# A change to a kernel

A Trainium2 kernel in raw Bass. Each change is traced through the code before it is run; then its result is given, and at the end why.

## The inputs

The reference program's inputs, by name, type and shape:

~~~text
x: float32 [64, 64, 288]
cond_1152: float32 [64, 288]
L0_cond_w_qkv: float32 [288, 864]
L0_cond_b_qkv: float32 [864]
L0_cond_w_proj: float32 [288, 288]
L0_cond_b_proj: float32 [288]
L0_cond_w_fc1: float32 [288, 1152]
L0_cond_b_fc1: float32 [1152]
L0_cond_w_fc2: float32 [1152, 288]
L0_cond_b_fc2: float32 [288]
L0_cond_w_ada: float32 [288, 1728]
L0_cond_b_ada: float32 [1728]
L1_cond_w_adaln: float32 [288, 1728]
L1_cond_b_adaln: float32 [1728]
L1_cond_w_qkv: float32 [288, 864]
L1_cond_b_qkv: float32 [864]
L1_cond_w_proj: float32 [288, 288]
L1_cond_b_proj: float32 [288]
L1_cond_w_gate: float32 [288, 4]
L1_cond_w1: float32 [4, 288, 1152]
L1_cond_b1: float32 [4, 1152]
L1_cond_w2: float32 [4, 1152, 288]
L1_cond_b2: float32 [4, 288]
~~~

## The kernel

This version passes the check below. Parts that the changes do not touch are left out, as marked.

~~~python
import concourse.bass as bass
from concourse import mybir
from contextlib import ExitStack
F32 = mybir.dt.float32
F32R = mybir.dt.float32r
I32 = mybir.dt.int32
ALU = mybir.AluOpType
ACT = mybir.ActivationFunctionType
AX = mybir.AxisListType
P = 128
NSEQ, SEQ, D = 64, 64, 288
HEADS = 16
HD = D // HEADS
HID = 4 * D
EXPERTS = 4
TOKENS = NSEQ * SEQ
TILES = TOKENS // P
BLK = 2 * P
NB = TOKENS // BLK
MCH = HID // P
EPS = 1e-6
LAYERS = 2
TAIL = D - 2 * P
MB = 4 * P
LARGE, SMALLB = 13, 9
# ... lines 26 to 28 left out
NBLK = LARGE + SMALLB
ENTRY = [x for k in range(8) for x in (LARGE + k, k)] + list(range(8, LARGE)) + [LARGE + 8]
# ... lines 31 to 35 left out
H0 = EXPERTS + 2
PAYLOAD = H0 + D
# ... lines 38 to 42 left out
BANK_HEADS = 512 // SEQ
PAIRS = [(0, 0, P), (1, 1, P), (0, 2, P), (1, 3, P), (2, 0, P), (3, 1, P), (4, 4, 3 * TAIL)]
# ... lines 45 to 50 stand in the diff
UP_BYTES, DN_BYTES = 4 * UP_COLS, 4 * DN_COLS
PIECES = 2 * EXPERTS + 1
# ... lines 53 to 55 left out
def build(nc, x, cond, w_qkv, b_qkv, w_proj, b_proj, w_up, b_up, w_down, b_down, w_ada, b_ada,
          w_gate, out):
    ctx = ExitStack()
    with ctx:
        def sb(name, shape, dt=F32):
            return ctx.enter_context(nc.sbuf_tensor(name, shape, dt))
        def sem(name):
            return ctx.enter_context(nc.semaphore(name))
        X = sb("X", [P, TILES, D])
        hs = [sb(f"hs{i}", [P, 5, MB], F32R) for i in range(2)]
        htok = sb("htok", [P, 8, PAYLOAD])
# ... lines 67 to 85 left out
        earlier = sb("earlier", [P, P])
        ones = sb("ones", [P, P])
        below = sb("below", [P, EXPERTS, EXPERTS])
        rank_of = sb("rank_of", [P, 2, EXPERTS])
        region = sb("region", [P, EXPERTS])
        ids = sb("ids", [P, TILES, 2])
        beats = sb("beats", [P, 4, EXPERTS, EXPERTS])
        beats2 = sb("beats2", [P, 4, EXPERTS, EXPERTS])
        rankv = sb("rankv", [P, 4, EXPERTS])
        choice = [sb(f"choice{i}", [P, 2, 4, EXPERTS]) for i in range(2)]
        sel = [sb(f"sel{i}", [P, 4, EXPERTS]) for i in range(2)]
        acc = [sb(f"acc{i}", [P, EXPERTS]) for i in range(2)]
        accd = sb("accd", [P, EXPERTS])
        place = sb("place", [P, 4, EXPERTS])
        where = sb("where", [P, 2, 4, EXPERTS])
        posf = sb("posf", [P, 2, 4])
        pos = sb("pos", [P, 2, TILES], I32)
# ... lines 103 to 113 left out
        bounds = sb("bounds", [P, NBLK, 3])
# ... lines 115 to 117 left out
        reached = sb("reached", [P, NBLK, 5])
        eidx = sb("eidx", [P, NBLK])
# ... lines 120 to 133 stand in the diff
        class Region:
            def __init__(self, at):
# ... lines 136 to 204 left out
        total = nc.dram_tensor("total", (TOKENS + MB, D), F32).ap()
# ... lines 206 to 209 left out
        scores = ctx.enter_context(nc.psum_tensor("scores", [P, 1024], F32))
        probT_ps = ctx.enter_context(nc.psum_tensor("probT_ps", [P, 1024], F32))
        gemm = [ctx.enter_context(nc.psum_tensor(f"gemm{i}", [P, 512], F32)) for i in range(2)]
        tbank = [ctx.enter_context(nc.psum_tensor(f"tbank{i}", [P, 512], F32)) for i in range(2)]
        logits_ps = [probT_ps[:, 512 * t + 3 * P:512 * t + 3 * P + EXPERTS] for t in range(2)]
        prefix_ps, count_ps = scores[:, 512:512 + 4 * EXPERTS], scores[:, 544:544 + EXPERTS]
        up_ps = [scores[:, 0:MB], scores[:, MB:2 * MB]]
        down_ps = [probT_ps[:, 0:D], probT_ps[:, 512:512 + D], gemm[0][:, 0:D], gemm[1][:, 0:D]]
# ... lines 218 to 227 left out
        put = [sem(f"put{i}") for i in range(4)]
        blank_done, blank_out, total_out = map(sem, ("blank_done", "blank_out", "total_out"))
        const_done, route_const, silu_done, silu_mm, silu_sb = map(sem, (
# ... lines 231 to 237 left out
        ln_xc, ln_x, ln_T, ln_c, ln_h = map(sem, ("ln_xc", "ln_x", "ln_T", "ln_c", "ln_h"))
        h_hi, h_lo, ht_mm, ht_sb, ids_done = map(sem, ("h_hi", "h_lo", "ht_mm", "ht_sb", "ids_done"))
        qk_mm, qk_sb, v_mm, v_sb = map(sem, (
            "qk_mm", "qk_sb", "v_mm", "v_sb"))
        s_row, s_mm, s_max, s_sub, s_exp = map(sem, ("s_row", "s_mm", "s_max", "s_sub", "s_exp"))
        pt_mm, pt_sb, pv_mm, o_rec, o_norm = map(sem, (
# ... lines 244 to 251 stand in the diff
                mm = pe.matmul(dst, stationary(a, rows), moving(b, rows),
                               start=(n == 0), stop=(n == len(PAIRS) - 1))
            return mm
# ... lines 255 to 386 left out
        def route_constants(pool):
            def triangle(out_ap, pattern, start, across):
                pool.affine_select(out=out_ap, in_=out_ap, compare_op=ALU.is_ge, fill=0.0,
                                   base=start, pattern=pattern, channel_multiplier=across).then_inc(route_const, 1)
            def ramp(n, out_ap, pattern, start, across=0):
                pool.wait_ge(route_const, n)
                pool.iota(out_ap, pattern, base=start, channel_multiplier=across,
                          allow_small_or_imprecise_dtypes=True).then_inc(route_const, 1)
            pool.memset(earlier[:, :], 1.0).then_inc(route_const, 1)
            pool.memset(below[:, :, :], 1.0).then_inc(route_const, 1)
            pool.memset(etri[:, :, :], 1.0).then_inc(route_const, 1)
            pool.memset(ends[:, 0:1], 0.0).then_inc(route_const, 1)
# ... lines 399 to 405 stand in the diff
            triangle(below[:, :, :], [[1, EXPERTS], [-1, EXPERTS]], -1, 0)
# ... lines 407 to 409 left out
            ramp(n + 1, region[:, :], [[STRIDE, EXPERTS]], 0)
# ... lines 411 to 434 left out
        def start_tensor(pe):
            pe.wait_ge(const_done, 4)
            pe.wait_ge(silu_done, 1)
            for s, (c0, c1) in enumerate(((0, P), (P, 2 * P), (2 * P, D))):
                mm = pe.transpose(scores[0:c1 - c0, s * NSEQ:(s + 1) * NSEQ], scond[:, c0:c1], ident[0:NSEQ, 0:NSEQ])
# ... lines 440 to 458 left out
        def ge(eng, s, value):
            if value > 0:
                eng.wait_ge(s, value)
# ... lines 462 to 481 left out
        def attention(l):
            L = NB * l
            def steps(body, after={}):
                for s in range(NB + DEPTH[l]):
# ... lines 486 to 488 left out
            def at(s, k):
# ... lines 490 to 506 stand in the diff
                    if l == 0:
# ... lines 508 to 590 left out
                def _(pool):
# ... lines 592 to 595 left out
                        pool.tensor_copy(dst, src).then_inc(w2_done, 1)
# ... lines 597 to 607 stand in the diff
                            for k in range(2):
# ... lines 609 to 633 stand in the diff
                @block.scalar
# ... lines 635 to 730 left out
                def _(dve):
# ... lines 732 to 784 left out
                    def ln2(b):
# ... lines 786 to 795 left out
                        for t in range(2):
                            dve.wait_ge(ln_c, 2 * L + 2 * b + t + 1)
                            row = row_tile(b, t)[:, H0:PAYLOAD]
                            dve.scalar_tensor_tensor(out=row, in0=row, scalar=rstd[1][:, t:t + 1], in1=modf_bc[:, t, 0:D],
                                                     op0=ALU.mult, op1=ALU.add).then_inc(ln_h, 1)
                    linked = [0]
                    def link(op):
                        op.then_inc(route, 1)
# ... lines 804 to 838 stand in the diff
                            op.then_inc(table_step, 1)
                            done[0] += 1
                            dve.wait_ge(table_step, done[0])
                        cnt, counts = count_ps, [P, EXPERTS, 8]
                        large, small = slice(0, LARGE), slice(LARGE, NBLK)
                        link2(dve.tensor_tensor(more[:, :, :], cnt.unsqueeze(2).to_broadcast(counts),
                                                steps_of[:, 0, :].unsqueeze(1).to_broadcast(counts), ALU.is_ge))
# ... lines 846 to 857 left out
                        link2(dve.tensor_reduce(out=sends[:, :], in_=pre[:, :, :], axis=AX.X, op=ALU.add))
                        link2(dve.tensor_copy(bounds[:, large, :], ends[:, 1:EXPERTS].unsqueeze(1).to_broadcast([P, LARGE, 3])))
                        link2(dve.tensor_copy(bounds[:, small, :], sends[:, 0:3].unsqueeze(1).to_broadcast([P, SMALLB, 3])))
                        link2(dve.tensor_tensor(reached[:, :, 1:4], jidx[:, :].unsqueeze(2).to_broadcast([P, NBLK, 3]),
                                                bounds[:, :, :], ALU.is_ge))
                        link2(dve.tensor_reduce(out=eidx[:, :], in_=reached[:, :, 1:4], axis=AX.X, op=ALU.add))
# ... lines 864 to 870 stand in the diff
                                                       op0=ALU.mult, op1=ALU.add))
                        link2(dve.scalar_tensor_tensor(out=kidx[:, :], in0=eidx[:, :], scalar=float(STRIDE // UNIT), in1=kidx[:, :],
                                                       op0=ALU.mult, op1=ALU.add))
                        link2(dve.tensor_tensor(unused[:, :], jidx[:, small], sends[:, 3:4].to_broadcast([P, SMALLB]), ALU.is_ge))
                        link2(dve.scalar_tensor_tensor(out=kidx[:, small], in0=unused[:, :], scalar=float(EXPERTS * STRIDE // UNIT), in1=kidx[:, small],
# ... lines 876 to 882 stand in the diff
                            if l == 0 and b == 0 and t == 0:
# ... lines 884 to 887 left out
                            dve.reciprocal(rden[t][:, :], res[:, :, HD]).then_inc(o_rec, 1)
# ... lines 889 to 892 left out
                    def body(s):
# ... lines 894 to 905 left out
                        if l and gate is not None:
                            for t in range(2):
                                dve.wait_ge(lg_mm, 2 * gate + t + 1)
                                dve.tensor_copy(row_tile(gate, t)[:, 0:EXPERTS], logits_ps[t]).then_inc(lg_sb, 1)
                        attn_low(s, 0)
                        attn_low(s, 1)
                        norm_low(s, 0)
# ... lines 913 to 920 stand in the diff
                        b = at(s, ST_PV)
                        if b is not None:
                            dve.wait_ge(gate_in[b % 2], 32 * (NB // 2 * l + b // 2 + 1))
                            for t in range(2):
                                ge(dve, x_attn, 2 * L + 2 * (b - 1) + t + 1)
                                dve.wait_ge(pj_mm, 2 * L + 2 * b + t + 1)
                                dve.tensor_tensor(y[:, t, :], tbank[t][:, 0:D], gate_bc[:, 2 * (b % 2) + t, :], ALU.mult).then_inc(y_gate, 1)
# ... lines 928 to 953 left out
                def _(pe):
# ... lines 955 to 971 left out
                    def score(s, t):
# ... lines 973 to 976 left out
                        for n, (c, part) in enumerate(((0, 0), (1, 0), (0, 1), (1, 1))):
                            place = 2 * c + part
# ... lines 979 to 985 left out
                            for g in range(HEADS // HG):
                                h = place * (HEADS // HG) + g
                                for half in range(2):
                                    js = slice((2 * t + half) * SEQ, (2 * t + half + 1) * SEQ)
                                    mm = pe.matmul(scores[half * SEQ:(half + 1) * SEQ, h * SEQ:(h + 1) * SEQ],
# ... lines 991 to 999 left out
                    def prob_transposes(s, t):
# ... lines 1001 to 1004 left out
                        pairs = prob[t][:, :, :].rearrange("p h k -> p (h k)")
                        for c in range(2):
                            ge(pe, pt_sb, 4 * L + 4 * b + 2 * t + c - 1)
                            if t == 0:
                                free(s - 1, c)
                            for q in range(4):
                                n = 4 * c + q
# ... lines 1012 to 1033 stand in the diff
                        if n < 2:
                            pe.wait_ge(v_sb, 8 * L + 8 * b + 4 * n + 4)
# ... lines 1036 to 1039 left out
                        mm = seven(pe, gemm[n % 2][:, 0:BLK], lambda s, r: wqk[0:r, s, col:col + P],
# ... lines 1041 to 1050 left out
                    def weighted_values(s, t):
                        b = at(s, ST_PV)
                        if b is not None:
# ... lines 1054 to 1057 left out
                            for n in range(HEADS // 2):
                                for half in range(2):
                                    mm = pe.matmul(tbank[t][half * SEQ:(half + 1) * SEQ, n * 2 * VW:(n + 1) * 2 * VW],
# ... lines 1061 to 1140 left out
        z_bias = [sem(f"z_bias{l}") for l in range(LAYERS)]
# ... lines 1142 to 1146 left out
        zgate_in, x_mlp = map(sem, ("zgate_in", "x_mlp"))
        p_in = [[sem(f"p_in{i}{h}") for h in range(2)] for i in range(2)]
        p_out = [[sem(f"p_out{i}{h}") for h in range(2)] for i in range(2)]
# ... lines 1150 to 1157 stand in the diff
                         up_d[one, :, :].rearrange("o p n -> p (o n)")).then_inc(upw_in[i], 16)
            sp.dma_start(up[i][0:3 * TAIL, 4, :].bitcast(F32),
                         upt_d[one, :, :].rearrange("o p n -> p (o n)")).then_inc(upw_in[i], 16)
            sp.dma_start(bup[i][:, :], bup_d[one, :, :].rearrange("o p n -> p (o n)")).then_inc(upw_in[i], 16)
        def load_slot_dn(sp, i, e):
            sp.dma_start(dn[i][:, :].bitcast(F32),
                         dn_d[bass.ds(e, 1), :, :].rearrange("o p n -> p (o n)")).then_inc(dnw_in[i], 16)
# ... lines 1165 to 1175 left out
            return 12 * ((p + 1) // 2) + 5 * (p // 2) + ((2 if is_up(p) else 1) * min(c, 6 if is_up(p) else 5))
        def mlp(l):
# ... lines 1178 to 1183 stand in the diff
            def piece_of(n):
                if l or n < piece_at(0):
# ... lines 1186 to 1188 left out
            with nc.Block() as block:
                @block.sync
                def _(sp):
# ... lines 1192 to 1269 left out
                    else:
                        sp.wait_ge(total_out, 16 * NB)
# ... lines 1272 to 1278 stand in the diff
                            e = sp.value_load(table[0:1, 1, j:j + 1], min_val=0, max_val=EXPERTS - 1)
                            if b >= 2:
                                sp.wait_ge(m_lo[l], 3 * (b - 1))
                                sp.wait_ge(idx_done, b - 1)
                                sp.wait_ge(cw_in, b - 1)
# ... lines 1284 to 1293 left out
                        for q in range(4):
                            rs = slice(q * TOKENS // 4, (q + 1) * TOKENS // 4)
                            sp.dma_start(out[rs, :], total[rs, :]).then_inc(out_done, 16)
                        sp.wait_ge(out_done, 64)
                        sp.wait_ge(add_done, 16 * to[nblk])
                @block.gpsimd
                def _(pool):
                    if l == 0:
                        for b in range(nblk):
                            for t in range(4):
# ... lines 1304 to 1344 stand in the diff
                def _(act):
                    act.activation(warm[:, 1:2], mhalf[:, 1:2], ACT.Gelu_apprx_tanh)
                    def rows_hi(b, k):
                        i, cols = b % 2, tiles[b] * P
                        if k == 0:
                            ge(act, f1_mm[l], MCH * (b - 1))
# ... lines 1351 to 1386 left out
                def _(dve):
# ... lines 1388 to 1395 left out
                    def split_lo(p, c):
                        dve.wait_ge(p_hi, split_steps(p, c + 1))
                        if is_up(p):
                            cs = slice(c * HID // 6, (c + 1) * HID // 6)
                            dve.tensor_tensor(up[1][:, 2:4, cs], upraw[1][:, 2:4, cs], up[1][:, 0:2, cs].bitcast(F32),
                                              ALU.subtract).then_inc(p_lo, 1)
                            low = up[1][2 * TAIL:3 * TAIL, 4, cs]
                            dve.tensor_tensor(low, wrawC[2 * TAIL:3 * TAIL, cs], low.bitcast(F32), ALU.subtract).then_inc(p_lo, 1)
                        else:
                            ms = DN_SLICES[c]
# ... lines 1406 to 1466 stand in the diff
                        if n > 2:
                            dve.wait_ge(f2_mm[l], downs(n - 2))
                        cols = slice(0, tiles[b] * P)
                        dve.tensor_copy(gelu_hi[n % 3][:, cols], gel[n % 3][:, cols]).then_inc(g_hi[l], 1)
                        dve.wait_ge(g_hi[l], n + 1)
                        dve.tensor_tensor(gelu_lo[n % 3][:, cols], gel[n % 3][:, cols], gelu_hi[n % 3][:, cols].bitcast(F32),
                                          ALU.subtract).then_inc(g_lo[l], 1)
                        if l == 0 and b == 0:
                            dve.wait_ge(wd_hi, m + 1)
                            dve.tensor_tensor(dn_lo(0, m, m + 1), dn_raw(0, m, m + 1), dn_hi(0, m, m + 1).bitcast(F32),
                                              ALU.subtract).then_inc(wd_lo, 1)
                        if b and m == 1:
                            add_bias(b - 1)
                        if b and m in (2, 3):
# ... lines 1481 to 1490 stand in the diff
                @block.tensor
                def _(pe):
                    def rows_T(b, k):
# ... lines 1494 to 1501 left out
                        for t in range(tiles[b]):
                            row = htok[:, 4 * i + t, H0:]
                            n = P if k < 2 else TAIL
                            mm = pe.transpose(bank[0:n, t * P:(t + 1) * P], row[:, k * P:k * P + n], ident[:, :])
# ... lines 1506 to 1517 left out
                    def rows_down(n):
# ... lines 1519 to 1525 left out
                        for t in range(tiles[b]):
# ... lines 1527 to 1529 left out
                            for q, (a, w) in enumerate(((gelu_hi, dn_hi), (gelu_hi, dn_lo), (gelu_lo, dn_hi))):
                                mm = pe.matmul(down_ps[t], a[n % 3][:, ts], w(i, m, m + 1),
# ... lines 1532 to 1550 left out
def kernel(x, cond_1152, L0_cond_w_qkv, L0_cond_b_qkv, L0_cond_w_proj, L0_cond_b_proj, L0_cond_w_fc1,
# ... lines 1552 to 1559 left out
    def given(name, a, shape=None):
# ... lines 1561 to 1564 left out
        return nc.dram_tensor(name, a.shape, mybir.dt.from_np(a.dtype), kind="ExternalInput").ap()
# ... lines 1566 to 1590 left out
~~~

## The check

Each version is built for the chip and then run in the instruction-level simulator with its race detector on. The run must end, and the outputs must be finite and agree with the reference within bounds. A version can fail by a data race, a semaphore race, a deadlock, NaN or inf, wrong values, a read of memory that it has not written, or a refusal by the build. The simulator fills memory that was never written with NaN and refuses most reads of bytes that still belong to an earlier tile.

## Change 1, to the kernel above

~~~diff
--- before.py
+++ after.py
@@ -45,6 +45,7 @@
 VW = HD + 1
 BIAS = 3 * TAIL
 W_TAIL = 3 * TAIL + 2
+PLACED = [(b, 2) for b in range(0, TOKENS // BLK - 2, 2)] + [(TOKENS // BLK - 2, 1), (TOKENS // BLK - 1, 1)]
 ST_LN1, ST_QK, ST_SCORE, ST_PV, ST_LN2, ST_GATE, ST_ROUTE = range(7)
 DEPTH = (ST_LN2, ST_ROUTE)
 UP_COLS, DN_COLS = 5 * HID, 2 * MCH * D + D
@@ -120,14 +121,18 @@
         kidx = sb("kidx", [P, NBLK])
         table = sb("table", [P, 2, NBLK], I32)
         onehot = sb("onehot", [P, NBLK, EXPERTS])
-        barred = sb("barred", [P, NBLK, EXPERTS])
-        idx = [sb(f"idx{i}", [P, 4, 2], I32) for i in range(2)]
+        idx = [sb(f"idx{i}", [P, 4, 2], I32) for i in range(3)]
+        ysmall = sb("ysmall", [P, 2, D])
         own4 = sb("own4", [P, 4, EXPERTS])
-        rest4 = sb("rest4", [P, 4, EXPERTS])
-        pair = sb("pair", [P, 4, 2])
-        pmax = sb("pmax", [P, 4])
-        euler = sb("euler", [P, 4, 2])
-        psum4 = sb("psum4", [P, 4])
+        second = sb("second", [P, 4, EXPERTS])
+        best = sb("best", [P, 4])
+        next_best = sb("next_best", [P, 4])
+        gap = [sb(f"gap{i}", [P, 4]) for i in range(2)]
+        odds = [sb(f"odds{i}", [P, 4]) for i in range(2)]
+        euler = sb("euler", [P, 4])
+        denom = sb("denom", [P, 4])
+        share = sb("share", [P, 2, 4])
+        shares = sb("shares", [P, 2, 4, EXPERTS])
         cw = [sb(f"cw{i}", [P, 4]) for i in range(2)]
         base = (nc.sbuf_base + 31) // 32 * 32
         top = nc.sbuf_usable_end
@@ -244,8 +249,9 @@
             "pt_mm", "pt_sb", "pv_mm", "o_rec", "o_norm"))
         ot_mm, os_hi, os_lo, os_one, pj_mm, y_gate, x_attn = map(sem, (
             "ot_mm", "os_hi", "os_lo", "os_one", "pj_mm", "y_gate", "x_attn"))
-        lg_mm, lg_sb, route, chosen, px_mm, px_sb, pos_done, table_step, table_done = map(sem, (
-            "lg_mm", "lg_sb", "route", "chosen", "px_mm", "px_sb", "pos_done", "table_step", "table_done"))
+        lg_mm, lg_sb, route, chosen, px_mm, px_sb, pos_done, table_step, table_done, hot_done, gap_done, odds_done, wt_done = map(sem, (
+            "lg_mm", "lg_sb", "route", "chosen", "px_mm", "px_sb", "pos_done", "table_step", "table_done", "hot_done",
+            "gap_done", "odds_done", "wt_done"))
         def seven(pe, dst, stationary, moving, w_first, tail=3 * TAIL):
             for n, (ws, xs, rows) in enumerate(PAIRS[:-1] + [(4, 4, tail)]):
                 a, b = (ws, xs) if w_first else (xs, ws)
@@ -399,7 +405,7 @@
             pool.memset(ends[:, EXPERTS:EXPERTS + 1], float(LARGE)).then_inc(route_const, 1)
             pool.memset(reached[:, :, 0:1], 1.0).then_inc(route_const, 1)
             pool.memset(reached[:, :, 4:5], 0.0).then_inc(route_const, 1)
-            pool.memset(euler[:, :, :], 2.718281828459045).then_inc(route_const, 1)
+            pool.memset(euler[:, :], 2.718281828459045).then_inc(route_const, 1)
             n = 8
             pool.wait_ge(route_const, n)
             triangle(earlier[:, :], [[1, P]], -1, -1)
@@ -490,17 +496,26 @@
                 return s - k if 0 <= s - k < NB else None
             def routed(s):
                 b = at(s, ST_GATE)
-                return b // 2 if l and b is not None and b % 2 else None
+                for q, (b0, n) in enumerate(PLACED):
+                    if l and b == b0 + n - 1:
+                        return q
+                return None
             def placed(s):
                 return routed(s - 1)
-            def scattered(s):
-                if placed(s) == NB // 2 - 1:
-                    return [NB - 3, NB - 2, NB - 1]
-                for back in range(2):
-                    q = placed(s - 1 - back)
-                    if q is not None and q < NB // 2 - 1:
-                        return [2 * q + back]
-                return []
+            def group_of(b):
+                return [q for q, (b0, n) in enumerate(PLACED) if b0 <= b < b0 + n][0]
+            def scattered(s, late):
+                found = []
+                for b in range(NB if l else 0):
+                    b0, n = PLACED[group_of(b)]
+                    ready = b0 + n - 1 + ST_GATE + 1
+                    if b >= NB - 4 and b == b0:
+                        step, at_end = ready, True
+                    else:
+                        step, at_end = ready + 1 + (b - b0 if b < NB - 4 else 0), False
+                    if (step, at_end) == (s, late):
+                        found.append(b)
+                return found
             with nc.Block() as block:
                 @block.sync
                 def _(sp):
@@ -597,11 +612,13 @@
                     if l:
                         init_vbd(pool, l)
                     def pow_rstd(k, b):
+                        landed()
                         pool.wait_ge(ln_ve[k], L + b + 1)
                         ge(pool, (ln_x, ln_h)[k], 2 * L + 2 * b)
                         pool.tensor_tensor(rstd[k][:, :], vareps[k][:, :], mhalf[:, :], ALU.pow).then_inc(ln_rstd[k], 1)
                     def scatter(b):
-                        pool.wait_ge(pos_done, b // 2 + 1)
+                        pool.wait_ge(pos_done, group_of(b) + 1)
+                        pool.wait_ge(wt_done, group_of(b) + 1)
                         pool.wait_ge(ids_done, b + 1)
                         pool.wait_ge(ln_h, 2 * L + 2 * b + 2)
                         for t in range(2):
@@ -609,25 +626,45 @@
                                 pool.indirect_dma_start(
                                     out=rows1, out_offset=bass.IndirectOffsetOnAxis(ap=pos[:, k, 2 * b + t:2 * b + t + 1], axis=0),
                                     in_=row_tile(b, t), in_offset=None).then_inc(put[b % 4], 16)
-                        pool.wait_ge(put[b % 4], 64 * (b // 4 + 1))
+                        sent.append(b)
+                    sent = []
+                    def landed():
+                        for b in sent:
+                            pool.wait_ge(put[b % 4], 64 * (b // 4 + 1))
+                        sent.clear()
+                    def odds_of(q):
+                        n = 2 * PLACED[q][1]
+                        landed()
+                        pool.wait_ge(gap_done, q + 1)
+                        pool.tensor_tensor(odds[q % 2][:, 0:n], euler[:, 0:n], gap[q % 2][:, 0:n], ALU.pow).then_inc(odds_done, 1)
                     def body(s):
-                        for b in scattered(s):
-                            scatter(b)
+                        if placed(s) is not None:
+                            odds_of(placed(s))
+                        if s < NB + ST_PV:
+                            for b in scattered(s, False):
+                                scatter(b)
                         b = at(s, ST_LN1)
                         if b is not None:
                             pow_rstd(0, b)
                         b = at(s, ST_LN2)
                         if b is not None:
                             pow_rstd(1, b)
+                        if s >= NB + ST_PV:
+                            for b in scattered(s, False):
+                                scatter(b)
                         b = at(s, ST_PV)
                         if b is not None:
+                            landed()
                             for t in range(2):
                                 pool.wait_ge(y_gate, 2 * L + 2 * b + t + 1)
                                 pool.tensor_tensor(X[:, 2 * b + t, :], X[:, 2 * b + t, :], y[:, t, :], ALU.add).then_inc(x_attn, 1)
                         b = at(s, ST_LN2)
                         if b is not None:
                             if l:
+                                landed()
                                 pool.tensor_copy(htok[:, row_slots(b), EXPERTS:H0], ids[:, 2 * b:2 * b + 2, :]).then_inc(ids_done, 1)
+                        for b in scattered(s, True):
+                            scatter(b)
                     steps(body, {} if l else {0: lambda: ada_scale(pool, 4), 1: lambda: ada_scale(pool, 7),
                                               2: lambda: (ada_scale(pool, 10), init_blank(pool)),
                                               3: lambda: route_constants(pool)})
@@ -804,35 +841,54 @@
                         linked[0] += 1
                         dve.wait_ge(route, linked[0])
                     def rank(q):
-                        i, full = q % 2, [P, 4, EXPERTS, EXPERTS]
-                        dve.wait_ge(lg_sb, 4 * q + 4)
-                        lg = htok[:, 4 * (q % 2):4 * (q % 2) + 4, 0:EXPERTS]
-                        link(dve.tensor_tensor(beats[:, :, :, :], lg.unsqueeze(2).to_broadcast(full),
+                        b0, n = PLACED[q]
+                        i, n = q % 2, 2 * n
+                        full, pairs = [P, n, EXPERTS, EXPERTS], [P, 2, n, EXPERTS]
+                        dve.wait_ge(lg_sb, 2 * b0 + n)
+                        lg = htok[:, 2 * (b0 % 4):2 * (b0 % 4) + n, 0:EXPERTS]
+                        link(dve.tensor_tensor(beats[:, 0:n, :, :], lg.unsqueeze(2).to_broadcast(full),
                                                lg.unsqueeze(3).to_broadcast(full), ALU.is_ge))
-                        link(dve.tensor_tensor(beats[:, :, :, :], beats[:, :, :, :],
+                        link(dve.tensor_tensor(beats[:, 0:n, :, :], beats[:, 0:n, :, :],
                                                below[:, :, :].unsqueeze(1).to_broadcast(full), ALU.mult))
-                        link(dve.tensor_tensor(beats2[:, :, :, :], beats[:, :, :, :],
-                                               beats[:, :, :, :].rearrange("p t i j -> p t j i"), ALU.subtract))
-                        link(dve.tensor_reduce(out=rankv[:, :, :], in_=beats2[:, :, :, :], axis=AX.X, op=ALU.add))
-                        pairs = [P, 2, 4, EXPERTS]
-                        link(dve.tensor_tensor(choice[i][:, :, :, :], rankv[:, :, :].unsqueeze(1).to_broadcast(pairs),
+                        link(dve.tensor_tensor(beats2[:, 0:n, :, :], beats[:, 0:n, :, :],
+                                               beats[:, 0:n, :, :].rearrange("p t i j -> p t j i"), ALU.subtract))
+                        link(dve.tensor_reduce(out=rankv[:, 0:n, :], in_=beats2[:, 0:n, :, :], axis=AX.X, op=ALU.add))
+                        link(dve.tensor_tensor(choice[i][:, :, 0:n, :], rankv[:, 0:n, :].unsqueeze(1).to_broadcast(pairs),
                                                rank_of[:, :, :].unsqueeze(2).to_broadcast(pairs), ALU.is_equal))
-                        link(dve.tensor_tensor(sel[i][:, :, :], choice[i][:, 0, :, :], choice[i][:, 1, :, :], ALU.add))
-                        link(dve.tensor_reduce(out=accd[:, :], in_=sel[i][:, :, :].rearrange("p t e -> p e t"), axis=AX.X, op=ALU.add))
+                        link(dve.tensor_tensor(second[:, 0:n, :], choice[i][:, 1, 0:n, :], lg, ALU.mult))
+                        link(dve.tensor_reduce(out=next_best[:, 0:n], in_=second[:, 0:n, :], axis=AX.X, op=ALU.add))
+                        link(dve.tensor_reduce(out=best[:, 0:n], in_=lg, axis=AX.X, op=ALU.max))
+                        dve.tensor_tensor(gap[i][:, 0:n], next_best[:, 0:n], best[:, 0:n], ALU.subtract).then_inc(gap_done, 1)
+                        link(dve.tensor_tensor(sel[i][:, 0:n, :], choice[i][:, 0, 0:n, :], choice[i][:, 1, 0:n, :], ALU.add))
+                        link(dve.tensor_reduce(out=accd[:, :], in_=sel[i][:, 0:n, :].rearrange("p t e -> p e t"), axis=AX.X, op=ALU.add))
                         if q:
                             dve.tensor_tensor(acc[i][:, :], acc[1 - i][:, :], accd[:, :], ALU.add).then_inc(chosen, 1)
                         else:
                             dve.tensor_copy(acc[i][:, :], accd[:, :]).then_inc(chosen, 1)
+                    def weights_of(q):
+                        b0, n = PLACED[q]
+                        i, n = q % 2, 2 * n
+                        pairs = [P, 2, n, EXPERTS]
+                        dve.wait_ge(odds_done, q + 1)
+                        link(dve.tensor_scalar(denom[:, 0:n], odds[i][:, 0:n], 1.0, None, ALU.add))
+                        link(dve.reciprocal(share[:, 0, 0:n], denom[:, 0:n]))
+                        link(dve.tensor_tensor(share[:, 1, 0:n], odds[i][:, 0:n], share[:, 0, 0:n], ALU.mult))
+                        link(dve.tensor_tensor(shares[:, :, 0:n, :], choice[i][:, :, 0:n, :],
+                                               share[:, :, 0:n].unsqueeze(3).to_broadcast(pairs), ALU.mult))
+                        dve.tensor_tensor(htok[:, 2 * (b0 % 4):2 * (b0 % 4) + n, 0:EXPERTS], shares[:, 0, 0:n, :],
+                                          shares[:, 1, 0:n, :], ALU.add).then_inc(wt_done, 1)
                     def rows_of(q):
-                        i, pairs = q % 2, [P, 2, 4, EXPERTS]
+                        b0, n = PLACED[q]
+                        i, n = q % 2, 2 * n
+                        pairs = [P, 2, n, EXPERTS]
                         dve.wait_ge(px_mm, q + 1)
-                        dve.tensor_tensor(place[:, :, :], prefix_ps.rearrange("p (t e) -> p t e", e=EXPERTS),
-                                          region[:, :].unsqueeze(1).to_broadcast([P, 4, EXPERTS]), ALU.add).then_inc(px_sb, 1)
+                        dve.tensor_tensor(place[:, 0:n, :], prefix_ps[:, 0:n * EXPERTS].rearrange("p (t e) -> p t e", e=EXPERTS),
+                                          region[:, :].unsqueeze(1).to_broadcast([P, n, EXPERTS]), ALU.add).then_inc(px_sb, 1)
                         dve.wait_ge(px_sb, q + 1)
-                        link(dve.tensor_tensor(where[:, :, :, :], choice[i][:, :, :, :],
-                                               place[:, :, :].unsqueeze(1).to_broadcast(pairs), ALU.mult))
-                        link(dve.tensor_reduce(out=posf[:, :, :], in_=where[:, :, :, :], axis=AX.X, op=ALU.add))
-                        dve.tensor_copy(pos[:, :, 4 * q:4 * q + 4], posf[:, :, :]).then_inc(pos_done, 1)
+                        link(dve.tensor_tensor(where[:, :, 0:n, :], choice[i][:, :, 0:n, :],
+                                               place[:, 0:n, :].unsqueeze(1).to_broadcast(pairs), ALU.mult))
+                        link(dve.tensor_reduce(out=posf[:, :, 0:n], in_=where[:, :, 0:n, :], axis=AX.X, op=ALU.add))
+                        dve.tensor_copy(pos[:, :, 2 * b0:2 * b0 + n], posf[:, :, 0:n]).then_inc(pos_done, 1)
                     def block_table():
                         done = [0]
                         def link2(op):
@@ -864,7 +920,8 @@
                         link2(dve.tensor_tensor(bounds[:, :, :], bounds[:, :, :], reached[:, :, 1:4], ALU.mult))
                         link2(dve.tensor_reduce(out=kidx[:, :], in_=bounds[:, :, :], axis=AX.X, op=ALU.max))
                         link2(dve.tensor_tensor(kidx[:, :], jidx[:, :], kidx[:, :], ALU.subtract))
-                        link2(dve.tensor_tensor(onehot[:, :, :], reached[:, :, 0:4], reached[:, :, 1:5], ALU.subtract))
+                        dve.tensor_tensor(onehot[:, :, :], reached[:, :, 0:4], reached[:, :, 1:5], ALU.subtract).then_inc(hot_done, 1)
+                        dve.wait_ge(hot_done, 1)
                         link2(dve.tensor_tensor(behind[:, :, :], onehot[:, large, :], nsmall[:, :].unsqueeze(1).to_broadcast([P, LARGE, EXPERTS]), ALU.mult))
                         link2(dve.tensor_reduce(out=nbehind[:, :], in_=behind[:, :, :], axis=AX.X, op=ALU.add))
                         link2(dve.scalar_tensor_tensor(out=kidx[:, large], in0=kidx[:, large], scalar=float(MB // UNIT), in1=nbehind[:, :],
@@ -876,7 +933,6 @@
                                                        op0=ALU.mult, op1=ALU.max))
                         dve.tensor_scalar(table[:, 0, :], kidx[:, :], float(UNIT), None, ALU.mult).then_inc(table_done, 1)
                         dve.tensor_copy(table[:, 1, :], eidx[:, :]).then_inc(table_done, 1)
-                        dve.tensor_scalar(barred[:, :, :], onehot[:, :, :], -3.0e38, None, ALU.mult).then_inc(table_done, 1)
                     def values_norm(s, t):
                         b = at(s, ST_PV)
                         if b is not None:
@@ -913,8 +969,9 @@
                         norm_low(s, 1)
                         q = placed(s)
                         if q is not None:
+                            weights_of(q)
                             rows_of(q)
-                            if q == NB // 2 - 1:
+                            if q == len(PLACED) - 1:
                                 block_table()
                         if 1 in norms:
                             ln2(norms[1])
@@ -1012,22 +1069,23 @@
                                 mm = pe.transpose(probT_ps[:, n * P:(n + 1) * P], pairs[:, n * P:(n + 1) * P], ident[:, :])
                             mm.then_inc(pt_mm, 1)
                     def prefixes(s, q):
-                        i = q % 2
+                        i, n = q % 2, 2 * PLACED[q][1]
                         pe.wait_ge(chosen, q + 1)
                         b = at(s, ST_SCORE)
                         if b is not None:
                             pe.wait_ge(s_sub, 4 * L + 4 * b + 4)
                         ge(pe, px_sb, q)
-                        mm = pe.matmul(prefix_ps, earlier[:, :], sel[i][:, :, :].rearrange("p t e -> p (t e)"), start=True, stop=False)
-                        by_tile = prefix_ps.rearrange("p (t e) -> p t e", e=EXPERTS)
-                        for t in range(3):
-                            n = 3 - t
-                            mm = pe.matmul(by_tile[:, t + 1:, :], ones[:, :], sel[i][:, t, :].unsqueeze(1).to_broadcast([P, n, EXPERTS]),
-                                           start=False, stop=(q == 0 and t == 2))
+                        mm = pe.matmul(prefix_ps[:, 0:n * EXPERTS], earlier[:, :], sel[i][:, 0:n, :].rearrange("p t e -> p (t e)"),
+                                       start=True, stop=False)
+                        by_tile = prefix_ps[:, 0:n * EXPERTS].rearrange("p (t e) -> p t e", e=EXPERTS)
+                        for t in range(n - 1):
+                            rest = [P, n - 1 - t, EXPERTS]
+                            mm = pe.matmul(by_tile[:, t + 1:, :], ones[:, :], sel[i][:, t, :].unsqueeze(1).to_broadcast(rest),
+                                           start=False, stop=(q == 0 and t == n - 2))
                         if q:
-                            mm = pe.matmul(by_tile, ones[:, :], acc[1 - i][:, :].unsqueeze(1).to_broadcast([P, 4, EXPERTS]),
+                            mm = pe.matmul(by_tile, ones[:, :], acc[1 - i][:, :].unsqueeze(1).to_broadcast([P, n, EXPERTS]),
                                            start=False, stop=True)
-                        if q == NB // 2 - 1:
+                        if q == len(PLACED) - 1:
                             mm = pe.matmul(count_ps, ones[:, :], acc[i][:, :], start=True, stop=True)
                         mm.then_inc(px_mm, 1)
                     def queries_keys(b, n):
@@ -1150,8 +1208,9 @@
         p_hi, p_lo = map(sem, ("p_hi", "p_lo"))
         upw_in = [sem(f"upw_in{i}") for i in range(2)]
         dnw_in = [sem(f"dnw_in{i}") for i in range(2)]
-        idx_done, cw_in, pw_in, pw_done, cw_step, cw_done, g_in, add_done = map(sem, (
-            "idx_done", "cw_in", "pw_in", "pw_done", "cw_step", "cw_done", "g_in", "add_done"))
+        idx_done, cw_in, pw_in, pw_done, cw_done, add_done = map(sem, (
+            "idx_done", "cw_in", "pw_in", "pw_done", "cw_done", "add_done"))
+        g_in = [sem(f"g_in{i}") for i in range(2)]
         def load_slot_up(sp, i, e):
             one = bass.ds(e, 1)
             sp.dma_start(up[i][:, 0:4, :].bitcast(F32).rearrange("p s n -> p (s n)"),
@@ -1178,6 +1237,10 @@
             nblk = MLP_BLOCKS[l]
             N = nblk * MCH
             tiles, to = TILES_OF[l], TILES_TO[l]
+            def sums(b, t):
+                return ysmall[:, t, :] if tiles[b] == 2 else y[:, t, :]
+            def same_sums(b):
+                return max([a + 1 for a in range(b) if tiles[a] == tiles[b]], default=0)
             def downs(n):
                 b, m = divmod(n, MCH)
                 return MCH * to[b] + (tiles[b] * m if b < nblk else 0)
@@ -1272,7 +1335,7 @@
                         for i in range(4):
                             sp.wait_ge(put[i], 64 * NB // 4)
                         load_rows(0, 0)
-                        sp.wait_ge(table_done, 3)
+                        sp.wait_ge(table_done, 2)
                         for b in range(1, nblk):
                             j = ENTRY[b]
                             r0 = sp.value_load(table[0:1, 0, j:j + 1], min_val=0, max_val=(SLOT_BLOCKS - 1) * MB)
@@ -1304,41 +1367,34 @@
                                 pool.wait_ge(z_gate[l], 4 * b + t + 1)
                                 pool.tensor_tensor(X[:, 4 * b + t, :], X[:, 4 * b + t, :], y[:, t, :], ALU.add).then_inc(x_mlp, 1)
                         return
-                    def power(b):
-                        pool.wait_ge(pw_in, b + 1)
-                        nt = tiles[b]
-                        pool.tensor_tensor(pair[:, 0:nt, :], euler[:, 0:nt, :], pair[:, 0:nt, :], ALU.pow).then_inc(pw_done, 1)
                     def fetch_gates(b):
                         pool.wait_ge(idx_done, b + 1)
                         ge(pool, z_gate[l], to[max(0, b - 1)])
                         for t in range(tiles[b]):
                             pool.indirect_dma_start(
                                 out=gates_of(b, t), out_offset=None, in_=gate_f[1],
-                                in_offset=bass.IndirectOffsetOnAxis(ap=idx[b % 2][:, t, 1:2], axis=0)).then_inc(g_in, 16)
-                        pool.wait_ge(g_in, 16 * to[b + 1])
+                                in_offset=bass.IndirectOffsetOnAxis(ap=idx[b % 3][:, t, 1:2], axis=0)).then_inc(g_in[b % 2], 16)
                     def add_rows(b):
                         late = b >= nblk - LATE
+                        ge(pool, add_done, 16 * to[b])
                         if b == nblk - LATE:
                             pool.wait_ge(out_done, 64)
                         for t in range(tiles[b]):
                             pool.wait_ge(z_gate[l], to[b] + t + 1)
-                            token = bass.IndirectOffsetOnAxis(ap=idx[b % 2][:, t, 0:1], axis=0)
+                            token = bass.IndirectOffsetOnAxis(ap=idx[b % 3][:, t, 0:1], axis=0)
                             if late:
                                 pool.indirect_dma_start(
-                                    out=out, out_offset=token, in_=y[:, t, :], in_offset=None, compute_op=ALU.add,
+                                    out=out, out_offset=token, in_=sums(b, t), in_offset=None, compute_op=ALU.add,
                                     bounds_check=TOKENS - 1, oob_is_err=False).then_inc(add_done, 16)
                             else:
                                 pool.indirect_dma_start(
-                                    out=total, out_offset=token, in_=y[:, t, :], in_offset=None,
+                                    out=total, out_offset=token, in_=sums(b, t), in_offset=None,
                                     compute_op=ALU.add).then_inc(add_done, 16)
-                        pool.wait_ge(add_done, 16 * to[b + 1])
-                    power(0)
                     fetch_gates(0)
                     for b in range(nblk):
                         if b:
                             add_rows(b - 1)
                         if b + 1 < nblk:
-                            power(b + 1)
                             fetch_gates(b + 1)
                     add_rows(nblk - 1)
                 @block.scalar
@@ -1406,61 +1462,44 @@
                             dve.tensor_tensor(dn_lo(1, *ms), dn_raw(1, *ms), dn_hi(1, *ms).bitcast(F32), ALU.subtract).then_inc(p_lo, 1)
                     def add_bias(b):
                         if l:
-                            ge(dve, add_done, 16 * to[b])
+                            ge(dve, add_done, 16 * to[same_sums(b)])
                         else:
                             ge(dve, x_mlp, 4 * b)
                         db = dn[b % 2][:, DB:DB + D].bitcast(F32) if l else dnraw[0][:, DB:DB + D]
                         for t in range(tiles[b]):
                             dve.wait_ge(f2_mm[l], downs(MCH * b + MCH - 1) + t + 1)
-                            dve.tensor_tensor(y[:, t, :], down_ps[t], db, ALU.add).then_inc(z_bias[l], 1)
+                            dve.tensor_tensor(sums(b, t) if l else y[:, t, :], down_ps[t], db, ALU.add).then_inc(z_bias[l], 1)
                             if b == nblk - 1:
                                 weigh(b, (t,))
                     def weigh(b, ts):
                         if l:
-                            dve.wait_ge(g_in, 16 * to[b + 1])
+                            dve.wait_ge(g_in[b % 2], 16 * sum(tiles[b % 2:b + 1:2]))
                             dve.wait_ge(cw_done, b + 1)
                         else:
                             dve.wait_ge(zgate_in, 32 * (b + 1))
                         for t in ts:
                             dve.wait_ge(z_bias[l], to[b] + t + 1)
                             if l:
-                                dve.scalar_tensor_tensor(out=y[:, t, :], in0=y[:, t, :], scalar=cw[b % 2][:, t:t + 1],
+                                dve.scalar_tensor_tensor(out=sums(b, t), in0=sums(b, t), scalar=cw[b % 2][:, t:t + 1],
                                                          in1=gates_of(b, t), op0=ALU.mult, op1=ALU.mult).then_inc(z_gate[l], 1)
                             else:
                                 dve.tensor_tensor(y[:, t, :], y[:, t, :], gate_bc[:, t, :], ALU.mult).then_inc(z_gate[l], 1)
-                    steps_done = [0]
-                    def link(op):
-                        op.then_inc(cw_step, 1)
-                        steps_done[0] += 1
-                        dve.wait_ge(cw_step, steps_done[0])
-                    def row_logits(b):
-                        i, nt, j = b % 2, tiles[b], ENTRY[b]
-                        full = [P, nt, EXPERTS]
+                    def row_weights(b):
+                        i, nt = b % 2, tiles[b]
                         meta = htok[:, 4 * i:4 * i + nt, :]
                         dve.wait_ge(rows_in[l][i], 16 * (b // 2 + 1))
-                        ge(dve, add_done, 16 * to[max(0, b - 1)])
-                        dve.tensor_copy(idx[i][:, 0:nt, :], meta[:, :, EXPERTS:H0]).then_inc(idx_done, 1)
-                        lg = meta[:, :, 0:EXPERTS]
-                        link(dve.tensor_tensor(own4[:, 0:nt, :], lg, onehot[:, j, :].unsqueeze(1).to_broadcast(full), ALU.mult))
-                        dve.tensor_tensor(rest4[:, 0:nt, :], lg, barred[:, j, :].unsqueeze(1).to_broadcast(full), ALU.add).then_inc(cw_in, 1)
-                        ge(dve, pw_done, b)
-                        link(dve.tensor_reduce(out=pair[:, 0:nt, 0], in_=own4[:, 0:nt, :], axis=AX.X, op=ALU.add))
+                        ge(dve, add_done, 16 * to[max(0, b - 2)])
+                        dve.tensor_copy(idx[b % 3][:, 0:nt, :], meta[:, :, EXPERTS:H0]).then_inc(idx_done, 1)
+                        ge(dve, cw_done, b)
+                        dve.tensor_tensor(own4[:, 0:nt, :], meta[:, :, 0:EXPERTS],
+                                          onehot[:, ENTRY[b], :].unsqueeze(1).to_broadcast([P, nt, EXPERTS]), ALU.mult).then_inc(cw_in, 1)
                         dve.wait_ge(cw_in, b + 1)
-                        link(dve.tensor_reduce(out=pair[:, 0:nt, 1], in_=rest4[:, 0:nt, :], axis=AX.X, op=ALU.max))
-                        link(dve.tensor_reduce(out=pmax[:, 0:nt], in_=pair[:, 0:nt, :], axis=AX.X, op=ALU.max))
-                        dve.tensor_tensor(pair[:, 0:nt, :], pair[:, 0:nt, :], pmax[:, 0:nt].unsqueeze(2).to_broadcast([P, nt, 2]),
-                                          ALU.subtract).then_inc(pw_in, 1)
-                    def row_weights(b):
-                        i, nt = b % 2, tiles[b]
-                        dve.wait_ge(pw_done, b + 1)
-                        link(dve.tensor_reduce(out=psum4[:, 0:nt], in_=pair[:, 0:nt, :], axis=AX.X, op=ALU.add))
-                        link(dve.reciprocal(pmax[:, 0:nt], psum4[:, 0:nt]))
-                        dve.tensor_tensor(cw[i][:, 0:nt], pair[:, 0:nt, 0], pmax[:, 0:nt], ALU.mult).then_inc(cw_done, 1)
+                        dve.tensor_reduce(out=cw[i][:, 0:nt], in_=own4[:, 0:nt, :], axis=AX.X, op=ALU.add).then_inc(cw_done, 1)
                     for k in range(3):
                         rows_lo(0, k)
                     if l:
-                        dve.wait_ge(table_done, 3)
-                        row_logits(0)
+                        dve.wait_ge(hot_done, 1)
+                        row_weights(0)
                     for n in range(N):
                         b, m = divmod(n, MCH)
                         dve.wait_ge(gelu_sb[l], n + 1)
@@ -1481,10 +1520,8 @@
                             weigh(b - 1, range(2 * (m - 2), min(2 * (m - 1), tiles[b - 1])))
                         if 4 <= m < 7 and b + 1 < nblk:
                             rows_lo(b + 1, m - 4)
-                        if l and m == 5:
-                            row_weights(b)
                         if l and m == 7 and b + 1 < nblk:
-                            row_logits(b + 1)
+                            row_weights(b + 1)
                         if piece_of(n):
                             split_lo(*piece_of(n))
                     add_bias(nblk - 1)
~~~

### Trace

1. Hunks in order.
   - PLACED adds nine routing groups.
   - SBUF tiles: `barred`, `rest4`, `pair`, `pmax`, `psum4` go. A third `idx`, `ysmall`, `gap`, `odds`, `share`, `shares` and small scratch come in.
   - Semaphores: `hot_done`, `gap_done`, `odds_done`, `wt_done` are new, `g_in` becomes two, `cw_step` goes.
   - `euler` shrinks to [P,4].
   - `routed` and `scattered` are rewritten, `group_of` is added.
   - Pool: `scatter` loses its end wait and `landed` takes it; `odds_of` is added.
   - DVE: `rank`, `weights_of`, `rows_of` take n tiles; the onehot op signals `hot_done`.
   - PE: `prefixes` takes n tiles.
   - MLP: `sums`, `same_sums`, `idx[b % 3]`, moved add waits, `row_weights` instead of `row_logits` and a power.

2. Groups. NB = 4096/256 = 16. PLACED is (0,2),(2,2)...(12,2),(14,1),(15,1), indices 0..8. `routed` fires at steps b0+n-1+5: 6, 8, ..., 18, then 19, 20. `placed` is one later: 7, ..., 19, 20, 21. Layer 1 runs NB+6 = 22 steps, 0..21, so group 8 is placed at the last step.

3. Scatter steps.
   - For b < 12, ready is b0+7 and the step is b0+8 or b0+9, which is b+8 for both.
   - b=12: late at 19. b=13: step 20. b=14: late at 20. b=15: late at 21.
   - Each b occurs once, so each `put` gets 4 × 64 = 256, and the MLP waits `64 * NB // 4` = 256.

4. Is an `htok` slot overwritten while its scatter still reads? Block b+4 takes the slot at step b+8. On Pool the `ids` copy follows `landed()`, and scatter(b) stands earlier in that step: b=10 at 18 in the first branch, b=11 at 19 in the second, both before the copy. The centring writer and its `put` wait are in omitted lines that the diff does not alter.

5. Does step 19 lock up? There `pow_rstd(1, 15)` now precedes scatter(11). It waits `ln_ve[1]` at L+16 and `ln_h` at 2L+30. If `ln_ve` for block 15 needed slot 3 of `htok` free, Pool would wait on itself. What is printed: `ln2` waits `ln_c` for the `htok` row and multiplies by `rstd` separately. The producer of `vareps` is left out, so no such dependence is shown. This stays a residual risk.

6. `put` counts with the delayed wait. scatter(11) uses `put[3]`, scatter(12) `put[0]`, 13 and 14 use `put[1]` and `put[2]`, and scatter(15) uses `put[3]` only after `odds_of(8)` has called `landed()`. No two unwaited scatters share a semaphore.

7. Does scatter read finished weights? It waits `pos_done`, `wt_done`, `ids_done` and `ln_h`. `weights_of(q)` writes columns 0:4 at `2 * (b0 % 4)`: b0=12 gives 0:4, b0=14 gives 4:6, b0=15 gives 6:8, matching blocks modulo 4. `lg_sb` waits: 4, ..., 28, 30, 32.

8. Consecutive groups and `acc`. `prefixes(7)` reads `acc[0]`, and rank(8) overwrites `acc[0]` at step 20. rows_of(7) in step 20 waits `px_mm` 8. Is rank after it? The call is not printed. rank(8) waits `lg_sb` 32, which the logits copy of the same step supplies, and lines 906 to 920 run copy, norms, `rows_of` with no rank between. A rank before the copy would hang the old code too, so it belongs after `rows_of`. Likewise rank(7) and `acc[1]` at step 19. `sel` and `choice` of group q-2 have been consumed by then.

9. PSUM. `ge(pe, px_sb, q)` protects `prefix_ps` from the next group. For n=2 the loop has one matmul, into tile 1, then the `acc` matmul, stop=True. `count_ps` starts last, in the same bank, after the prefix group closes. The Trainium skill's PSUM page says `first_mm` clears bits and not data, so the finished prefixes remain.

10. `gap`/`odds` cycle. DVE writes `gap[i]`, Pool waits `gap_done` q+1, DVE waits `odds_done` q+1. rank(q+2) comes after `weights_of(q)`, so both halves are free. Step order: rank in s-1, `odds_of` first in s on Pool, `weights_of` in s on DVE; no cycle. `euler` is set by the `route_const` memset in layer 0. RAW steps in `weights_of` all use `link`. Values: best has odds 1, second e^(second-best), shares 1/(1+o) and o/(1+o), the old two-way softmax.

11. `hot_done`: the next readers of `onehot` follow `dve.wait_ge(hot_done, 1)`. `table_done` now receives two increments and SP waits 2.

12. MLP tiles: ENTRY gives 2,4 eight times, then 4 five times, then 2; 22 blocks.
   - `same_sums(1)`=0, `same_sums(2)`=1, `same_sums(3)`=2, `same_sums(17)`=17, `same_sums(21)`=15. Each waits for the last add that read the same buffer.
   - add_rows(b) begins with `ge(pool, add_done, 16 * to[b])`, so adds of two blocks never overlap and partial counts cannot mix. The read-modify-write loss that the DMA page warns of is closed there.

13. `idx[b % 3]`: row_weights(b) waits adds through b-3, the last user. Its gather was waited by `weigh(b-3)` through `g_in`. At b=2 the wait is 0 and idx[2] is fresh.

14. `g_in[b % 2]`: b=2 waits 16*(2+2)=64; b=3 waits 16*8=128. fetch(b+2) follows add_rows(b), whose `z_gate` wait implies that `g_in` for b was met. Gate buffers keep their old `z_gate` wait.

15. Deadlock in the MLP? row_weights(b+1) at m=7 of block b needs add(b-2); its weighing ran in block b-1, m=2 or 3. Pool at that point waits at most `idx_done` b+2, supplied by the same call's copy. The add(b-2) was issued earlier. No cycle. The last block weighs per tile.

16. `own4` rewrite waits `cw_done` b; the reduce waits `cw_in` b+1; `cw` is waited through `cw_done`. SP reloads `htok` after `cw_in` and `idx_done` b-1, the last metadata readers.

17. Space, by tensor sizes alone: `ysmall` 2304, `idx` 32, scratch 352, against 512 removed: +2176 bytes a partition. The total cannot be formed from the printed lines. Semaphores grow by four, total also unseen.

18. Weighing: nothing printed fails. The riskiest new access is the unwaited scatter reading `htok` and `pos`, closed by `landed()` before each Pool write and by the retained `put` waits. Residual risks are the step 19 order, then space. The forecast is a pass.

Verdict before the run: it passes the check (chance of passing: 77 in 100).

### Result

The version passed the check. It also gave the right result on a Trainium2 chip.

## Why change 1 passed

A near version failed with a semaphore race:

~~~text
SemaphoreRace: DVE (I-20677) waits for semaphore $248 g_in >= 32, which can be met by Pool (I-19247) (incremented it to 16), Pool (I-19250) (incremented it to 32) and also by Pool (I-19260) (incremented it to 80), Pool (I-19263) (incremented it to 96): on hardware the wait may pass after either.
~~~

From that version to this one:

~~~diff
--- before.py
+++ after.py
@@ -1209,6 +1209,7 @@
         upw_in = [sem(f"upw_in{i}") for i in range(2)]
         dnw_in = [sem(f"dnw_in{i}") for i in range(2)]
-        idx_done, cw_in, pw_in, pw_done, cw_step, cw_done, g_in, add_done = map(sem, (
-            "idx_done", "cw_in", "pw_in", "pw_done", "cw_step", "cw_done", "g_in", "add_done"))
+        idx_done, cw_in, pw_in, pw_done, cw_done, add_done = map(sem, (
+            "idx_done", "cw_in", "pw_in", "pw_done", "cw_done", "add_done"))
+        g_in = [sem(f"g_in{i}") for i in range(2)]
         def load_slot_up(sp, i, e):
             one = bass.ds(e, 1)
@@ -1373,5 +1374,5 @@
                             pool.indirect_dma_start(
                                 out=gates_of(b, t), out_offset=None, in_=gate_f[1],
-                                in_offset=bass.IndirectOffsetOnAxis(ap=idx[b % 3][:, t, 1:2], axis=0)).then_inc(g_in, 16)
+                                in_offset=bass.IndirectOffsetOnAxis(ap=idx[b % 3][:, t, 1:2], axis=0)).then_inc(g_in[b % 2], 16)
                     def add_rows(b):
                         late = b >= nblk - LATE
@@ -1473,5 +1474,5 @@
                     def weigh(b, ts):
                         if l:
-                            dve.wait_ge(g_in, 16 * to[b + 1])
+                            dve.wait_ge(g_in[b % 2], 16 * sum(tiles[b % 2:b + 1:2]))
                             dve.wait_ge(cw_done, b + 1)
                         else:
~~~

The easiest place to break was the gate gathers. The old `fetch_gates` ended with `pool.wait_ge(g_in, 16 * to[b + 1])`, so block 1's gathers were not issued until block 0's had landed. The change removes that wait, and `fetch_gates(1)` no longer waits for `fetch_gates(0)` to complete.

The near version kept one `g_in`. DVE's wait for 32, block 0's two tiles, could then be met with help from block 1's gathers, which the message shows reaching 80 and 96. That is the message's rule. The Trainium skill's DMA page gives the same one: two DMAs in flight sharing a semaphore can fill each other's count.

Here `g_in[b % 2]` separates neighbouring blocks, and `16 * sum(tiles[b % 2:b + 1:2])` counts only one parity: 32 for block 0, 64 for block 1, 64 for block 2, 128 for block 3.

Reuse of one parity is ordered as well. `fetch_gates(b + 2)` follows `add_rows(b)`. That call waits `z_gate[l]` for every tile of block b, and those increments come from `weigh` after its `g_in` wait. So no increment for block b+2 can meet block b's wait. This part comes from the code.

The trace in hindsight. The forecast was right. Step 14 decided it: its 64 and 128 recount correctly, and its chain from `add_rows(b)` through `z_gate` to the `g_in` wait is the real protection. It did not spell out that the removed end wait lets blocks 0 and 1 overlap, and step 18 named the scatter as the riskiest access instead. Steps 4, 5 and 8 rested partly on left-out lines: the centring writer, the producer of `vareps` and the call of `rank`. The passing run settles, for the simulator, the feared lock-up at step 19, and the build settles the space and semaphore totals left open in step 17. The chip's right result is a separate observation.

To carry over. When a change removes the wait that ended each block's DMA issue, check whether two blocks' DMAs can now be in flight on one semaphore; if it is split by parity, recount each parity's target and find the wait that orders block b+2's issue after block b's wait, or after the increments that this wait counts.
